# A change to a kernel

A Trainium2 kernel in raw Bass for eight cores. Each change is traced through the code before it is run; then its result is given, and at the end why.

## The inputs

From the reference program:

~~~python
kernel_name = 'mk_conv_preact_d2_conv_nchw8_758457'
_drawn_inputs = setup_inputs
def setup_inputs(seed: int = 0):
    np.random.seed(seed)
    _w = jnp.asarray
    def _rec_inputs():
        import jax
        import jax.numpy as jnp
        _gk = jax.random.key(seed)
        x = 1.508e-05 + 1 * jax.random.normal(jax.random.fold_in(_gk, 1), (8, 8, 1024, 1024), jnp.float32)
        return x
    x = _rec_inputs()
    def _L0_conv_setup():
        import jax, jax.numpy as jnp
        from jax import lax
        import numpy as np
        K = 13
        SIGMA = 6.0
        C = 8
        PAD = K // 2
        def _scipy_gaussian_kernel_2d(kernel_size: int, sigma: float) -> np.ndarray:
            radius = int(4.0 * sigma + 0.5)
            x = np.arange(-radius, radius + 1, dtype=np.float64)
            g1d = np.exp(-0.5 / (sigma * sigma) * x * x)
            g1d /= g1d.sum()
            delta = np.zeros(kernel_size, dtype=np.float64)
            delta[kernel_size // 2] = 1.0
            padded = np.pad(delta, radius, mode='symmetric')
            k1d = np.convolve(padded, g1d, mode='valid')
            k2d = np.outer(k1d, k1d)
            return k2d.astype(np.float32)
        key = jax.random.key(seed)
        x = jax.random.normal(key, (8, C, 1024, 1024), dtype=jnp.float32)
        k2d = _scipy_gaussian_kernel_2d(K, SIGMA)
        w = jnp.tile(jnp.asarray(k2d)[None, None], (C, 1, 1, 1))
        return {'x': x, 'w': w}
    _L0_conv_all = _L0_conv_setup()
    _L0_conv_in = {k: v for k, v in _L0_conv_all.items() if k in ('w', )}
    del _L0_conv_all
    def _L1_conv_setup():
        import jax, jax.numpy as jnp
        import numpy as np
        from jax import lax
        TEMPERATURE = 1.0
        def binarize(w, temperature=TEMPERATURE):
            replace = jnp.clip(w, -1.0, 1.0)
            mean = jnp.mean(jnp.abs(w), axis=(-1, -2, -3), keepdims=True)
            binary = jnp.sign(jnp.clip(w / max(temperature, 0.0), -1.0, 1.0))
            return (lax.stop_gradient(binary - replace) + replace) * mean
        key = jax.random.key(seed)
        k1, k2, k3 = jax.random.split(key, 3)
        x = jax.random.normal(k1, (16, 8, 1024, 1024), dtype=jnp.float32)
        weight = jax.random.normal(k2, (8, 8, 3, 3), dtype=jnp.float32)
        bias = jax.random.normal(k3, (8,), dtype=jnp.float32)
        return {'x': x, 'weight': weight, 'bias': bias}
    _L1_conv_all = _L1_conv_setup()
    _L1_conv_in = {k: v for k, v in _L1_conv_all.items() if k in ('weight', 'bias', )}
    del _L1_conv_all
    return {
        "x": x,
        "L0_conv_w": _L0_conv_in["w"],
        "L1_conv_weight": _L1_conv_in["weight"],
        "L1_conv_bias": _L1_conv_in["bias"],
    }
def setup_inputs(seed=0):
    import zlib
    import numpy as np
    out = dict(_drawn_inputs(seed))
    spreads = {}
    factors = {'L0_conv_w': 24.349}
    for name, (base, spread) in spreads.items():
        noise = np.random.default_rng([zlib.crc32(name.encode()), seed]).standard_normal(out[name].shape)
        drawn = base * np.exp(spread * noise) if base else spread * noise
        out[name] = jnp.asarray(drawn.astype(out[name].dtype))
    for name, factor in factors.items():
        out[name] = (out[name] * factor).astype(out[name].dtype)
    return out
~~~

## The kernel

This version passes the check below. Parts that the changes do not touch are left out, as marked.

~~~python
CORES, C, H, W = 8, 8, 1024, 1024
NCH = C
GROUP_CH = 2
NG = NCH // GROUP_CH
P = 128
K0, PAD0 = 13, 6
RB, CB = 16, 8
A_OUT, J_OUT = H // RB, W // CB
J_IN = J_OUT + 2
CH = CB // 2
P_HALF = RB * CH
SUB = 3
TRIPLES = A_OUT // SUB
A_IN = A_OUT + 1
PARTS = 4
SUM, ALT, BELOW, ABOVE = range(PARTS)
BLK_W = 3 * P
NB = 2 * BLK_W
TAP_SPLIT = (RB - PAD0) * CB
NW = PARTS * BLK_W
XCOLS = A_IN * J_IN
EDGE = (H * W - (A_IN - 2) * RB * (J_IN - 3) * CB) // P
P_T = 8
A_T = SUB * P_T
TILES = -(-TRIPLES // P_T)
CHUNKS = NCH * TILES
GROUP_CHUNKS = GROUP_CH * TILES
STEPS = PARTS * TILES
PIECES = 2 * TILES
PIECE_ROWS = [A_T // 2 * n for n in range(PIECES - 1)]
PIECE_ROWS += [(PIECE_ROWS[-1] + A_IN) // 2, A_IN]
PX = P_T * J_IN
PY = P_T * J_OUT
ROW_ORDER = (1, 2, 0)
NBN = 16
UNIT_STEPS = (1, 2, 3, 2) * 4
WEIGHT_STEP = (8, 5)
RING = 6
LEAD = PARTS
SIGNS_CHUNK = CHUNKS - GROUP_CHUNKS
GSCALE = 16.0
WSCALE = 1024.0
EPS = 1e-5
WIN, STEP = 16, 14
NWIN = (H - WIN) // STEP + 1
UNITS = -(-NWIN // 2)
UN = 8
FIRST_PIECES = ((slice(0, 1), slice(0, CB // 2)), (slice(0, 1), slice(CB // 2, CB)), (slice(1, 2), slice(0, CB)))
def build(nc, xb, edge, band, w0, centre, bias0, band1, band1_edge, w1, bias1, gmask, y1, y2):
    from contextlib import ExitStack
    from concourse import mybir
    F32, F16 = mybir.dt.float32, mybir.dt.float16
    ALU, ACT, AX = mybir.AluOpType, mybir.ActivationFunctionType, mybir.AxisListType
    def after(engine, signal, count):
        if count > 0:
            engine.wait_ge(signal, count)
    with ExitStack() as ctx:
        def sb(name, shape, dt=F32):
            return ctx.enter_context(nc.sbuf_tensor(name, shape, dt))
        def sem(name):
            return ctx.enter_context(nc.semaphore(name))
        acc = ctx.enter_context(nc.psum_tensor("acc", [P, 8, 512], F32))
        xs = [sb(f"x{s}", [P, XCOLS]) for s in range(3)]
        xv = [x[:].rearrange("p (a j) -> p a j", a=A_IN) for x in xs]
        mixed = sb("mixed", [P, 2 * PX])
        halves = sb("halves", [P, RING * 2 * PX], F16)
        hi = [halves[:, (2 * r) * PX:(2 * r + 1) * PX] for r in range(RING)]
        lo = [halves[:, (2 * r + 1) * PX:(2 * r + 2) * PX] for r in range(RING)]
        sides = sb("sides", [P, RING * PX], F16)
        side = [sides[:, r * PX:(r + 1) * PX] for r in range(RING)]
        half_sum, half_alt = sb("half_sum", [P, PY]), sb("half_alt", [P, PY])
        square_buf = sb("square_buf", [P, 2 * PY], F16)
        yst = sb("yst", [P, 2 * SUB * PY])
        bandf = sb("bandf", [P, NB])
        weights = [sb(f"weights{s}", [P, 2 * NW], F16) for s in range(2)]
        whi = [w[:, 0:NW] for w in weights]
        wlo = [w[:, NW:] for w in weights]
        both = [w[:].rearrange("p (h n) -> p h n", h=2) for w in weights]
        ctr = sb("ctr", [P, 2 * P])
        edge_buf = sb("edge_buf", [P, 2 * GROUP_CH * EDGE])
        edges = [edge_buf[:, s * GROUP_CH * EDGE:(s + 1) * GROUP_CH * EDGE] for s in range(2)]
        w0_first, w0_rest = [t.rearrange("p (c k) -> p c k", k=K0 * K0) for t in (
            half_sum[:, 0:GROUP_CH * K0 * K0], yst[:, 0:(NCH - GROUP_CH) * K0 * K0])]
        xbn = sb("xbn", [P, (2 * NBN + 1) * 6])
        mv, wmax, bias_c = sb("mv", [P, 2]), sb("wmax", [P, C]), sb("bias_c", [P, NCH])
        average = sb("average", [P, P])
        act_gate = sb("act_gate", [P, 1])
        vpart, dev, var, root, rroot, twice, rsig, sigma, total = [
            sb(n, [P, 1]) for n in ("vpart", "dev", "var", "root", "rroot", "twice", "rsig", "sigma",
                                    "total")]
        mean, unmean, unmean2 = [sb(n, [P, NG]) for n in ("mean", "unmean", "unmean2")]
        gain = [sb(f"gain{s}", [P, 1]) for s in range(2)]
        wgain = [sb(f"wgain{s}", [P, 1]) for s in range(2)]
        unscale, half_scale, half_unscale, level, unlevel = [
            sb(n, [P, NCH]) for n in ("unscale", "half_scale", "half_unscale", "level", "unlevel")]
        ysum, ysq = sb("ysum", [P, SUB * CHUNKS]), sb("ysq", [P, SUB * CHUNKS])
        last_sum = sb("last_sum", [P, NCH])
        UC = 2 * W
        JP = J_OUT + 2
# ... lines 100 to 111 left out
        mask = sb("mask", [P, NG])
        part_sums = sb("part_sums", [P, 2 * NCH])
        own, own_sums, moments = sb("own", [P, NCH]), sb("own_sums", [P, 2 * NCH]), sb("moments", [P, 2])
        sel = sb("sel", [P, NG])
        mean_x, mean_y, vr, rt, rrt, tw, rs, gain_y, shift_n = [
            sb(n, [P, 1]) for n in ("mean_x", "mean_y", "vr", "rt", "rrt", "tw", "rs", "gain_y", "shift_n")]
        piece_loaded = [[sem(f"piece_loaded{s}_{n}") for n in range(PIECES)] for s in range(3)]
        edge_loaded = [sem(f"edge_loaded{s}") for s in range(2)]
        band_loaded = sem("band_loaded")
        const_loaded, w0_first_loaded, w0_rest_loaded = [
            sem(n) for n in ("const_loaded", "w0_first_loaded", "w0_rest_loaded")]
        signs_loaded = sem("signs_loaded")
        average_ready, act_gate_ready = sem("average_ready"), sem("act_gate_ready")
        wmax_ready, dve_step = sem("wmax_ready"), sem("dve_step")
        part_mean_ready, mean_summed, mean_ready = sem("part_mean_ready"), sem("mean_summed"), sem("mean_ready")
        part_var_ready, var_summed = sem("part_var_ready"), sem("var_summed")
        var_ready, root_ready, gain_ready = sem("var_ready"), sem("root_ready"), sem("gain_ready")
        wgain_ready, centre_added, whi_ready, wlo_ready, weights_ready = (
            sem("wgain_ready"), sem("centre_added"), sem("whi_ready"), sem("wlo_ready"), sem("weights_ready"))
        mixed_ready, centred, last_centred, last_row_ready = (
            sem("mixed_ready"), sem("centred"), sem("last_centred"), sem("last_row_ready"))
        hi_ready, lo_ready = sem("hi_ready"), sem("lo_ready")
        side_ready = [sem(f"side_ready{r}") for r in range(RING)]
        part_done, half_sum_ready, half_alt_ready, shared_ready, rows_ready, squared = (
            sem("part_done"), sem("half_sum_ready"), sem("half_alt_ready"), sem("shared_ready"), sem("rows_ready"),
            sem("squared"))
        y_stored = [sem(f"y_stored{s}") for s in range(2)]
        yin_loaded = [sem(f"yin_loaded{s}") for s in range(UN)]
        signs_ready, sums_ready, sums_done = sem("signs_ready"), sem("sums_ready"), sem("sums_done")
        vr_ready, rt_ready, tables_ready = sem("vr_ready"), sem("rt_ready"), sem("tables_ready")
        u_norm_ready, u_hi_ready, u_lo_ready = sem("u_norm_ready"), sem("u_hi_ready"), sem("u_lo_ready")
        first_hi_ready, first_lo_ready, first_split_ready = (
            sem("first_hi_ready"), sem("first_lo_ready"), sem("first_split_ready"))
        u_split_ready, u_conv_done = sem("u_split_ready"), sem("u_conv_done")
        added = [sem(f"added{s}") for s in range(UN)]
        stored = [sem(f"stored{s}") for s in range(4)]
        def has_last_row(n):
            return n % TILES == TILES - 1
        def triples(n, part):
            q = min(P_T, TRIPLES - P_T * (n % TILES))
            return q + 1 if part in (BELOW, ABOVE) and has_last_row(n) else q
        def part_rows(t, q):
            return t.rearrange("p (a j) -> p a j", j=J_IN)[:, 0:q, :]
        def part_source(n, part):
            q = triples(n, part)
            if part in (SUM, ALT):
                return part_rows(mixed[:, part * PX:(part + 1) * PX], q)
            return x_rows(n, 1 if part == BELOW else 0, q)
        def x_rows(n, d, q):
            a = A_T * (n % TILES) + d
            return xv[n // TILES % 3][:, a:a + SUB * (q - 1) + 1:SUB, :]
        def y_rows(n, i, q):
            s = n % 2
            tile = yst[:, s * SUB * PY:(s + 1) * SUB * PY].rearrange("p (a j) -> p a j", j=J_OUT)
            return tile[:, i:i + SUB * (q - 1) + 1:SUB, :]
        def middle_rows(t, q):
            return t[:, 0:q * J_OUT].rearrange("p (a j) -> p a j", j=J_OUT)
        def sums(part, q):
            banks = acc[:, 2 * part:2 * part + 2, :].rearrange("p b (a j) -> p (b a) j", j=J_OUT)
            return banks[:, 0:q, :]
# ... lines 172 to 174 left out
        def stats_chunk(n):
            return n % GROUP_CHUNKS == GROUP_CHUNKS - 2 and n // GROUP_CHUNKS + 1 < NG
        def own_triples(n, i):
            return len(range(A_T * (n % TILES) + i, min(A_T * (n % TILES + 1), A_OUT), SUB))
        def piece_of(k, n):
            return piece_loaded[k % 3][n], 16 * (k // 3 + 1)
        def tile_stored(n):
            return y_stored[n % 2], 16 * (n // 2 + 1)
        def windows(u):
            return range(min(2, NWIN - 2 * u))
        def unit_added(u):
            return added[u % UN], u // UN + 1
        def unit_stored(u):
            twice = (u % 4 == 0) + (u == UNITS - 1)
            return stored[u % 4], 16 * (u // 4 + 1 + twice)
        block = ctx.enter_context(nc.Block())
        @block.sync
        def _(sp):
            def load_piece(k, n):
                cols = slice(PIECE_ROWS[n] * J_IN, PIECE_ROWS[n + 1] * J_IN)
                sp.dma_start(xs[k % 3][:, cols], xb[k, :, cols]).then_inc(piece_loaded[k % 3][n], 16)
            def load_w0(dst, k0, k1, loaded):
                sp.dma_start(dst, w0[k0:k1].partition_broadcast(P)).then_inc(loaded, 16)
            def load_band(k):
                after(sp, wlo_ready, k)
                sp.dma_start(bandf[:], band[k]).then_inc(band_loaded, 16)
            def load_edge(g):
                sp.dma_start(edges[g % 2], edge[g]).then_inc(edge_loaded[g % 2], 16)
            def stack_side(m):
                r = m % RING
                sp.wait_ge(hi_ready, m + 1)
                sp.dma_start(side[r][0:P_HALF], hi[r][0:P_HALF]).then_inc(side_ready[r], 16)
                sp.wait_ge(lo_ready, m + 1)
                sp.dma_start(side[r][P_HALF:P], lo[r][0:P_HALF]).then_inc(side_ready[r], 16)
            def store_tile(n):
                k, t = divmod(n, TILES)
                s, q = n % 2, RB * A_T * t
                a = min(A_T, A_OUT - A_T * t)
                tile = yst[:, s * SUB * PY:s * SUB * PY + a * J_OUT]
                sp.wait_ge(rows_ready, SUB * (n + 1))
                rows = y1[k:k + 1, q:q + RB * a, :].rearrange("k (a r) w -> (k r) a w", r=RB)
                rows = rows.rearrange("r a (c j) -> r c a j", c=CB)
                rows = rows.rearrange("r c a j -> (r c) a j")
                sp.dma_start(rows, tile.rearrange("p (a j) -> p a j", a=a)).then_inc(y_stored[s], 16)
            def load_unit(u):
                s = u % UN
                if u >= UN:
                    sp.wait_ge(*unit_added(u - UN))
                for w in windows(u):
                    q = STEP * (2 * u + w)
                    sp.dma_start(yin[s][:, w * W:(w + 1) * W],
                                 y1[:, q:q + WIN, :].rearrange("c q w -> q c w")).then_inc(yin_loaded[s], 16)
            def store_unit(u):
# ... lines 228 to 237 left out
                else:
                    for half in range(2):
                        cols = slice(half * W // 2, (half + 1) * W // 2)
                        sp.wait_ge(added[u % UN], u // UN + 1 + half)
                        sp.dma_start(y2[q:H, :, cols].rearrange("r c e -> (r c) e"),
                                     out[C:P, cols]).then_inc(stored[u % 4], 16)
            for n in range(PIECES):
                load_piece(0, n)
# ... lines 246 to 249 left out
            load_band(0)
            sp.dma_start(ctr[:], centre).then_inc(const_loaded, 16)
            sp.dma_start(bias_c[:], bias0).then_inc(const_loaded, 16)
            load_w0(w0_rest, GROUP_CH, NCH, w0_rest_loaded)
            for n in range(PIECES - LEAD):
                load_piece(2, n)
            LEAD_U = 6
            FIRST_UNITS = [PARTS * CHUNKS - back for back in (6, 5, 3, 2)]
            for m in range(-LEAD, PARTS * CHUNKS):
# ... lines 259 to 262 left out
                if m in FIRST_UNITS:
                    sp.wait_ge(*tile_stored(CHUNKS - TILES))
                    load_unit(FIRST_UNITS.index(m))
                if ahead < CHUNKS:
# ... lines 267 to 293 left out
            for s in range(4):
                sp.wait_ge(*unit_stored(UNITS - 4 + (s - UNITS) % 4))
        @block.gpsimd
        def _(pool):
            def mix(n, part):
                q = triples(n, ALT)
                one, two = {SUM: (1, 2), ALT: (2, 1), BELOW: (3, 1), ABOVE: (0, 2)}[part]
                if part == SUM:
                    k, t = divmod(n, TILES)
                    for i in range(2 * t, min(2 * t + 3, PIECES)):
                        pool.wait_ge(*piece_of(k, i))
                if part in (SUM, ALT):
                    after(pool, lo_ready, PARTS * (n - 1) + part + 1)
                else:
                    pool.wait_ge(mixed_ready, PARTS * n + part)
                nc.gpsimd.tensor_tensor(part_source(n, part)[:, 0:q, :], x_rows(n, one, q), x_rows(n, two, q),
                                        ALU.add if part == SUM else ALU.subtract).then_inc(mixed_ready, 1)
            def add_halves(n):
                q = triples(n, ALT)
                total = middle_rows(half_alt, q)
                pool.wait_ge(half_alt_ready, n + 1)
                nc.gpsimd.tensor_tensor(total, total, middle_rows(half_sum, q), ALU.add).then_inc(shared_ready, 1)
            nc.gpsimd.memset(average[:], 1.0 / P).then_inc(average_ready, 1)
            for n in range(CHUNKS):
                mix(n, SUM)
                mix(n, ALT)
                if n % GROUP_CHUNKS == 0:
                    pool.wait_ge(part_mean_ready, n // GROUP_CHUNKS + 1)
                mix(n, BELOW)
                if n >= 2:
                    add_halves(n - 2)
                mix(n, ABOVE)
            add_halves(CHUNKS - 2)
            add_halves(CHUNKS - 1)
        @block.tensor
        def _(pe):
            def average_means(g):
                pe.wait_ge(part_mean_ready, g + 1)
                nc.tensor.matmul(mean_of_all, average[:], mv[:, 0:1], start=True, stop=True).then_inc(mean_summed, 1)
            def average_vars(g):
                pe.wait_ge(part_var_ready, g + 1)
                nc.tensor.matmul(var_of_all, average[:], vpart[:], start=True, stop=True).then_inc(var_summed, 1)
            pe.wait_ge(average_ready, 1)
            average_means(0)
            average_vars(0)
            for m in range(PARTS * CHUNKS):
                n, part = divmod(m, PARTS)
                k, r, q = n // TILES, m % RING, triples(n, part)
                if stats_chunk(n) and part == ALT:
                    pe.wait_ge(rows_ready, SUB * (n - 1) + BELOW)
                    average_means(n // GROUP_CHUNKS + 1)
                if stats_chunk(n) and part == BELOW:
                    pe.wait_ge(rows_ready, SUB * n)
                    average_vars(n // GROUP_CHUNKS + 1)
                if part == SUM:
                    after(pe, half_sum_ready, n)
                    pe.wait_ge(weights_ready, 2 * k + 1)
                elif part == ALT:
                    after(pe, half_alt_ready, n)
                    after(pe, rows_ready, SUB * (n - 1) + 1 if n >= 1 else 0)
                    pe.wait_ge(weights_ready, 2 * k + 2)
                elif n >= 1:
                    pe.wait_ge(rows_ready, SUB * (n - 1) + part)
# ... lines 357 to 428 left out
        def _(act):
            def take_root(g):
                act.wait_ge(var_ready, g + 1)
                nc.scalar.activation(root[:], var[:], ACT.Sqrt).then_inc(root_ready, 1)
            def centre_sum(n):
                g = n // GROUP_CHUNKS
                act.wait_ge(mixed_ready, PARTS * n + SUM + 1)
                act.wait_ge(mean_ready, g + 1)
                src = part_source(n, SUM)
                nc.scalar.activation(src, src, ACT.Identity, bias=unmean2[:, g:g + 1]).then_inc(centred, 1)
            def centre_last_rows(n):
                k, g = n // TILES, n // GROUP_CHUNKS
                rows = xv[k % 3][:, A_IN - 2:A_IN, :]
                nc.scalar.activation(rows, rows, ACT.Identity, bias=unmean[:, g:g + 1]).then_inc(last_centred, 1)
                act.wait_ge(last_centred, k + 1)
            def high_part(m):
# ... lines 445 to 454 left out
                nc.scalar.activation(part_rows(hi[m % RING], triples(n, part)), part_source(n, part), ACT.Identity,
                                     scale=gain[g % 2][:]).then_inc(hi_ready, 1)
            def copy_half_sum(n):
                k, q = n // TILES, triples(n, SUM)
                act.wait_ge(part_done, PARTS * n + SUM + 1)
                if n >= 1:
                    act.wait_ge(shared_ready, n)
                    act.wait_ge(rows_ready, SUB * (n - 1) + 1)
                nc.scalar.activation(middle_rows(half_sum, q), sums(SUM, q), ACT.Identity, bias=level[:, k:k + 1],
                                     scale=half_scale[:, k:k + 1]).then_inc(half_sum_ready, 1)
            def copy_half_alt(n):
                k, q = n // TILES, triples(n, ALT)
                act.wait_ge(part_done, PARTS * n + ALT + 1)
                after(act, rows_ready, SUB * n)
                nc.scalar.activation(middle_rows(half_alt, q), sums(ALT, q), ACT.Identity,
                                     scale=half_scale[:, k:k + 1]).then_inc(half_alt_ready, 1)
            def finish_last_row(n):
                k, q = n // TILES, triples(n, ABOVE)
                act.wait_ge(part_done, PARTS * n + ABOVE + 1)
                act.wait_ge(rows_ready, SUB * n + 1)
                nc.scalar.activation(y_rows(n, 0, q)[:, q - 1, :], sums(ABOVE, q)[:, q - 1, :], ACT.Identity,
                                     bias=level[:, k:k + 1], scale=unscale[:, k:k + 1],
                                     accum_out=last_sum[:, k:k + 1]).then_inc(last_row_ready, 1)
            def square_rows(n, i):
                k, q, done = n // TILES, own_triples(n, i), SUB * n + ROW_ORDER.index(i)
                junk = square_buf[:, done % 2 * PY:done % 2 * PY + q * J_OUT].rearrange("p (a j) -> p a j", j=J_OUT)
                act.wait_ge(rows_ready, done + 1)
                after(act, squared, done - 1)
                nc.scalar.activation(junk, y_rows(n, i, q), ACT.Square, bias=unlevel[:, k:k + 1],
                                     accum_out=ysq[:, done:done + 1]).then_inc(squared, 1)
            def high_weights(k):
                act.wait_ge(wgain_ready, k + 1)
                act.wait_ge(centre_added, k + 1)
                after(act, part_done, STEPS * (k - 1))
                nc.scalar.activation(whi[k % 2][:, NB:], bandf[:], ACT.Identity,
                                     scale=wgain[k % 2][:]).then_inc(whi_ready, 1)
            act.wait_ge(act_gate_ready, 1)
            nc.scalar.activation(act_gate[:], act_gate[:], ACT.Sqrt)
            take_root(0)
            centre_sum(0)
            high_part(0)
            high_weights(0)
            for m in range(1, LEAD):
                high_part(m)
            for n in range(CHUNKS):
                k, t = divmod(n, TILES)
                g, tile = divmod(n, GROUP_CHUNKS)
                for part in range(PARTS):
                    m = PARTS * n + part
                    if m + LEAD < PARTS * CHUNKS:
                        if part == SUM:
                            centre_sum(n + 1)
                        high_part(m + LEAD)
                    if part == ALT:
                        copy_half_sum(n)
                        if n >= 1:
                            square_rows(n - 1, 2)
                    if part == BELOW:
                        copy_half_alt(n)
                        if n >= 1:
                            square_rows(n - 1, 0)
                    if k + 1 < NCH and m % STEPS == WEIGHT_STEP[(k + 1) % GROUP_CH] + 1:
                        high_weights(k + 1)
                    if part == SUM and n >= 1:
                        square_rows(n - 1, 1)
                        if has_last_row(n - 1):
                            finish_last_row(n - 1)
                    if part == BELOW and tile == GROUP_CHUNKS - 2 and g + 1 < NG:
                        take_root(g + 1)
            square_rows(CHUNKS - 1, 1)
            square_rows(CHUNKS - 1, 2)
            finish_last_row(CHUNKS - 1)
            square_rows(CHUNKS - 1, 0)
            def split_unit(u):
                v = u % UN
                nw = len(windows(u))
                act.wait_ge(yin_loaded[v], 32 * (u // UN) + 16 * nw)
                if u == 2:
                    act.wait_ge(first_lo_ready, 3)
                else:
                    act.wait_ge(u_lo_ready, u - 2)
                nc.scalar.activation(u_nrm[u % 2][:, 0:nw * W], yin[v][:, 0:nw * W], ACT.Identity, bias=shift_n[:],
                                     scale=gain_y[:]).then_inc(u_norm_ready, 1)
                if u >= 4:
                    act.wait_ge(*unit_added(u - 4))
                act.wait_ge(u_norm_ready, u - 1)
                nc.scalar.activation(u_parts[u % 4][:, 0:nw, 0, :, 1:1 + J_OUT],
                                     u_nrm[u % 2].rearrange("p (w c j) -> p w c j", w=2, c=CB)[:, 0:nw],
                                     ACT.Identity).then_inc(u_hi_ready, 1)
            def first_high(u, ws, cs, ready):
                dst = u_parts[u][:, ws, 0, cs, 1:1 + J_OUT]
                src = yin[u].rearrange("p (w c j) -> p w c j", c=CB, j=J_OUT)[:, ws, cs]
                nc.scalar.activation(dst, src, ACT.Identity, bias=shift_n[:], scale=gain_y[:]).then_inc(ready, 1)
            def window_borders(u, w, lows, ready):
                dst = u_parts[u][:, w]
                act.wait_ge(first_lo_ready, lows)
                nc.scalar.activation(dst[:, :, CB - 1, 0:1], dst[:, :, 0, 1:2], ACT.Identity)
                nc.scalar.activation(dst[:, :, 0, J_OUT + 1:J_OUT + 2],
                                     dst[:, :, CB - 1, J_OUT:J_OUT + 1], ACT.Identity).then_inc(ready, 1)
            def borders(u):
                dst = u_parts[u % 4][:, 0:len(windows(u))]
                act.wait_ge(u_lo_ready, u)
                nc.scalar.activation(dst[:, :, :, CB - 1, 0:1], dst[:, :, :, 0, 1:2], ACT.Identity)
                nc.scalar.activation(dst[:, :, :, 0, J_OUT + 1:J_OUT + 2],
                                     dst[:, :, :, CB - 1, J_OUT:J_OUT + 1], ACT.Identity).then_inc(u_split_ready, 1)
            act.wait_ge(vr_ready, 1)
            nc.scalar.activation(rt[:], vr[:], ACT.Sqrt, scale=-1.0).then_inc(rt_ready, 1)
            act.wait_ge(tables_ready, 1)
            act.wait_ge(yin_loaded[0], 32)
# ... lines 564 to 574 left out
        def _(dve):
            steps = [0]
            def link(ins):
                steps[0] += 1
                ins.then_inc(dve_step, 1)
                dve.wait_ge(dve_step, steps[0])
            def x_stats(g, start, stop):
                for unit in range(start, stop):
                    c, n = divmod(unit, NBN)
                    k = GROUP_CH * g + c
                    a0, a1 = 1 + 4 * n, min(1 + 4 * (n + 1), A_IN - 1)
                    for i in range(PIECES):
                        if (a0 if n else 0) <= PIECE_ROWS[i] < a1:
                            dve.wait_ge(*piece_of(k, i))
                    last = nc.vector.bn_stats(xbn[:, unit * 6:(unit + 1) * 6], xv[k % 3][:, a0:a1, 1:J_IN - 2])
                    if unit == GROUP_CH * NBN - 1:
                        link(last)
            def edge_stats(g):
                dve.wait_ge(edge_loaded[g % 2], 16 * (g // 2 + 1))
                nc.vector.bn_stats(xbn[:, 2 * NBN * 6:], edges[g % 2])
            def x_mean_parts(g):
                nc.vector.bn_aggr(mv[:], xbn[:]).then_inc(part_mean_ready, 1)
            def x_var_parts(g):
                dve.wait_ge(mean_summed, g + 1)
                link(nc.vector.tensor_tensor(dev[:], mean_of_all, mv[:, 0:1], ALU.subtract))
                nc.vector.tensor_scalar(vpart[:], dev[:], dev[:], mv[:, 1:2], ALU.mult,
                                        ALU.add).then_inc(part_var_ready, 1)
                nc.vector.tensor_scalar(unmean2[:, g:g + 1], mean_of_all, -2.0, None, ALU.mult)
                nc.vector.tensor_scalar(unmean[:, g:g + 1], mean_of_all, -1.0, None, ALU.mult)
                nc.vector.tensor_scalar(mean[:, g:g + 1], mean_of_all, 1.0, None, ALU.mult).then_inc(mean_ready, 1)
                dve.wait_ge(mean_ready, g + 1)
            def x_gain(g):
                dve.wait_ge(var_summed, g + 1)
                nc.vector.tensor_scalar(var[:], var_of_all, 1.0, EPS, ALU.mult, ALU.add).then_inc(var_ready, 1)
                dve.wait_ge(root_ready, g + 1)
                link(nc.vector.reciprocal(rroot[:], root[:]))
                link(nc.vector.tensor_scalar(twice[:], var[:], rroot[:], root[:], ALU.mult, ALU.add))
                nc.vector.tensor_scalar(sigma[:], twice[:], 0.5, None, ALU.mult)
                link(nc.vector.reciprocal(rsig[:], twice[:]))
                nc.vector.tensor_scalar(gain[g % 2][:], rsig[:], 2.0 * GSCALE, None, ALU.mult).then_inc(gain_ready, 1)
                dve.wait_ge(gain_ready, g + 1)
            def largest_weight(src, k0, k1, loaded):
                dve.wait_ge(loaded, 16)
                nc.vector.tensor_reduce(wmax[:, k0:k1], src, AX.X, ALU.max,
                                        apply_absolute_value=True).then_inc(wmax_ready, 1)
            def weight_scale(k):
                g = k // GROUP_CH
                link(nc.vector.tensor_scalar(total[:], wmax[:, k:k + 1], sigma[:], 1.0 / WSCALE, ALU.add, ALU.mult))
                nc.vector.reciprocal(wgain[k % 2][:], total[:]).then_inc(wgain_ready, 1)
                nc.vector.tensor_scalar(level[:, k:k + 1], mean[:, g:g + 1], bias_c[:, k:k + 1], None, ALU.add)
                for scale, factor in ((unscale, 1.0), (half_scale, 0.5), (half_unscale, -0.5)):
                    nc.vector.tensor_scalar(scale[:, k:k + 1], total[:], factor / GSCALE, None, ALU.mult)
                nc.vector.tensor_scalar(unlevel[:, k:k + 1], mean[:, g:g + 1], bias_c[:, k:k + 1], -1.0,
                                        ALU.add, ALU.mult)
                dve.wait_ge(wgain_ready, k + 1)
            def add_centre(k):
                dve.wait_ge(band_loaded, 16 * (k + 1))
                bands = bandf[:].rearrange("p (t b o) -> p t b o", t=2, b=3)
                taps = ctr[:].rearrange("p (b o) -> p b o", b=2)
                for part, cols in ((ABOVE, slice(0, TAP_SPLIT)), (BELOW, slice(TAP_SPLIT, P))):
                    f = bands[:, part - BELOW, 0:2, cols]
                    last = nc.vector.scalar_tensor_tensor(out=f, in0=taps[:, :, cols], scalar=sigma[:], in1=f,
                                                          op0=ALU.mult, op1=ALU.add)
                last.then_inc(centre_added, 1)
            def low_weights(k):
                dve.wait_ge(whi_ready, k + 1)
                nc.vector.scalar_tensor_tensor(out=wlo[k % 2][:, NB:], in0=bandf[:], scalar=wgain[k % 2][:],
                                               in1=whi[k % 2][:, NB:], op0=ALU.mult,
                                               op1=ALU.subtract).then_inc(wlo_ready, 1)
            def mix_weights(k):
                dve.wait_ge(wlo_ready, k + 1)
                for part, op in ((SUM, ALU.add), (ALT, ALU.subtract)):
                    t0, t1, out = [both[k % 2][:, :, i * BLK_W:(i + 1) * BLK_W] for i in (ABOVE, BELOW, part)]
                    nc.vector.tensor_tensor(out, t0, t1, op).then_inc(weights_ready, 1)
            def low_half(m):
                n, part = divmod(m, PARTS)
                g, q = n // GROUP_CHUNKS, triples(n, part)
                dve.wait_ge(hi_ready, m + 1)
                nc.vector.scalar_tensor_tensor(out=part_rows(lo[m % RING], q), in0=part_source(n, part),
                                               scalar=gain[g % 2][:], in1=part_rows(hi[m % RING], q), op0=ALU.mult,
                                               op1=ALU.subtract).then_inc(lo_ready, 1)
            def finish_rows(n, i, part, scale, rest):
                k, q, done = n // TILES, triples(n, ALT), SUB * n + ROW_ORDER.index(i)
                dve.wait_ge(part_done, PARTS * n + part + 1)
                nc.vector.scalar_tensor_tensor(out=y_rows(n, i, q), in0=sums(part, q), scalar=scale[:, k:k + 1],
                                               in1=middle_rows(rest, q), op0=ALU.mult, op1=ALU.add,
                                               accum_out=ysum[:, done:done + 1]).then_inc(rows_ready, 1)
            def finish_middle(n):
                dve.wait_ge(half_alt_ready, n + 1)
                if n >= 2:
                    dve.wait_ge(squared, SUB * (n - 1))
                    dve.wait_ge(*tile_stored(n - 2))
                finish_rows(n, 1, ALT, half_unscale, half_sum)
            def finish_outer(n, i, part):
                dve.wait_ge(shared_ready, n + 1)
                if part == ABOVE and has_last_row(n):
                    dve.wait_ge(last_row_ready, n // TILES + 1)
                finish_rows(n, i, part, unscale, half_alt)
            def prepare_signs():
                dve.wait_ge(signs_loaded, 16 * 5)
                for raw, plus in ((b1f, pos), (edge1[:], edge_pos[:])):
                    link(nc.vector.tensor_scalar(plus, raw, 0.0, None, ALU.is_gt))
                    link(nc.vector.tensor_scalar(raw, raw, 0.0, None, ALU.is_lt))
                nc.vector.tensor_tensor(edge_pos[:], edge_pos[:], edge1[:], ALU.subtract)
                link(nc.vector.tensor_tensor(sign[:], pos, b1f, ALU.subtract))
                rows = sign[:].rearrange("p (t r c) -> p t r c", t=3, r=WIN)[:, :, 0:WIN:WIN - 1, :]
                nc.vector.tensor_tensor(rows, rows, edge_pos[:].rearrange("p (t r c) -> p t r c", t=3, r=2), ALU.add)
                link(nc.vector.tensor_reduce(wabs[:], w1s[:], AX.X, ALU.add, apply_absolute_value=True))
                nc.vector.tensor_scalar(oscale[:], wabs[:], 1.0 / (C * 9 * GSCALE), None, ALU.mult).then_inc(signs_ready, 1)
            def own_group():
                for c in range(GROUP_CH):
                    nc.vector.tensor_scalar(own[:, c::GROUP_CH], mask[:], float(P) / (GROUP_CH * H * W), None, ALU.mult)
                link(nc.vector.tensor_tensor(sel[:], mean[:], mask[:], ALU.mult))
                link(nc.vector.tensor_reduce(mean_x[:], sel[:], AX.X, ALU.add))
                link(nc.vector.tensor_tensor(mean_x[:], mean_x[:], bias_p[:], ALU.add))
            def tables():
# ... lines 691 to 697 left out
                nc.vector.tensor_reduce(part_sums[:, NCH:], ysq[:].rearrange("p (k t) -> p k t", k=NCH), AX.X,
                                        ALU.add).then_inc(sums_ready, 1)
                dve.wait_ge(sums_done, 1)
                for half in range(2):
# ... lines 702 to 705 left out
                link(nc.vector.scalar_tensor_tensor(out=vr[:], in0=moments[:, 0:1], scalar=moments[:, 0:1],
                                                    in1=moments[:, 1:2], op0=ALU.mult, op1=ALU.subtract))
                nc.vector.tensor_scalar(vr[:], vr[:], 0.0, -EPS, ALU.min, ALU.add).then_inc(vr_ready, 1)
                nc.vector.tensor_scalar(mean_y[:], moments[:, 0:1], mean_x[:], None, ALU.add)
                dve.wait_ge(rt_ready, 1)
# ... lines 711 to 715 left out
                nc.vector.tensor_scalar(shift_n[:], mean_y[:], rs[:], 2.0 * GSCALE, ALU.mult,
                                        ALU.mult).then_inc(tables_ready, 1)
            def low_windows(u, ws, cs, ready):
                src = u_nrm[u % 2].rearrange("p (w c j) -> p w c j", w=2, c=CB)[:, ws, cs]
                dst = u_parts[u % 4]
                nc.vector.tensor_tensor(dst[:, ws, 1, cs, 1:1 + J_OUT], src, dst[:, ws, 0, cs, 1:1 + J_OUT],
                                        ALU.subtract).then_inc(ready, 1)
            def normalise_windows(u, ws):
                cols = slice(ws.start * W, ws.stop * W)
                link(nc.vector.tensor_scalar(u_nrm[u][:, cols], yin[u][:, cols], gain_y[:], shift_n[:],
                                             ALU.mult, ALU.add))
            def u_low_half(u):
                dve.wait_ge(u_hi_ready, u)
                low_windows(u, slice(0, len(windows(u))), slice(0, CB), u_lo_ready)
            def add_banks(u, b0, b1):
                cols = slice(b0 * W // 2, b1 * W // 2)
                bank = 4 * (u % 2)
                nc.vector.scalar_tensor_tensor(
                    out=yout[u % 4][:, cols], in0=acc[:, bank + b0:bank + b1, :].rearrange("p b e -> p (b e)"),
                    scalar=oscale[:], in1=yin[u % UN][:, cols], op0=ALU.mult, op1=ALU.add).then_inc(added[u % UN], 1)
            nc.vector.memset(act_gate[:], 1.0).then_inc(act_gate_ready, 1)
            x_stats(0, 0, NBN)
            edge_stats(0)
            x_stats(0, NBN, GROUP_CH * NBN)
            x_mean_parts(0)
            x_var_parts(0)
            largest_weight(w0_first, 0, GROUP_CH, w0_first_loaded)
            x_gain(0)
            dve.wait_ge(wmax_ready, 1)
            dve.wait_ge(const_loaded, 16 * 2)
            weight_scale(0)
            add_centre(0)
            low_half(0)
            low_weights(0)
            mix_weights(0)
            for m in range(1, LEAD):
                if m == BELOW:
                    largest_weight(w0_rest, GROUP_CH, NCH, w0_rest_loaded)
                    dve.wait_ge(wmax_ready, 2)
                low_half(m)
            for n in range(CHUNKS):
                k, t = divmod(n, TILES)
                g, tile = divmod(n, GROUP_CHUNKS)
                for part in range(PARTS):
                    m = PARTS * n + part
                    if part == SUM and n >= 1:
                        finish_outer(n - 1, 2, BELOW)
                    if part == ALT and n >= 1:
                        finish_outer(n - 1, 0, ABOVE)
                    if part == ABOVE:
                        finish_middle(n)
                    if m + LEAD < PARTS * CHUNKS:
                        low_half(m + LEAD)
                    if g + 1 < NG:
                        step = PARTS * tile + part
                        if step < len(UNIT_STEPS):
                            if step == PARTS * TILES - 1:
                                edge_stats(g + 1)
                            x_stats(g + 1, sum(UNIT_STEPS[:step]), sum(UNIT_STEPS[:step + 1]))
                        if tile == GROUP_CHUNKS - 2:
                            if part == SUM:
                                x_mean_parts(g + 1)
                            if part == ALT:
                                x_var_parts(g + 1)
                            if part == BELOW:
                                x_gain(g + 1)
                    if k + 1 < NCH:
                        if m % STEPS == WEIGHT_STEP[(k + 1) % GROUP_CH]:
                            weight_scale(k + 1)
                            add_centre(k + 1)
                        if m % STEPS == WEIGHT_STEP[(k + 1) % GROUP_CH] + 1:
                            low_weights(k + 1)
                            mix_weights(k + 1)
                    if (n, part) == (SIGNS_CHUNK + 1, SUM):
                        prepare_signs()
                    if (n, part) == (SIGNS_CHUNK + 2, SUM):
                        own_group()
            finish_outer(CHUNKS - 1, 2, BELOW)
            finish_outer(CHUNKS - 1, 0, ABOVE)
            tables()
            dve.wait_ge(tables_ready, 1)
            dve.wait_ge(yin_loaded[0], 32)
            for n, (ws, cs) in enumerate(FIRST_PIECES):
                if cs.start == 0:
                    normalise_windows(0, ws)
                dve.wait_ge(first_hi_ready, n + 1)
                low_windows(0, ws, cs, first_lo_ready)
            dve.wait_ge(yin_loaded[1], 32)
            normalise_windows(1, slice(0, 2))
            u_low_half(1)
            for n in (CHUNKS - 2, CHUNKS - 1):
# ... lines 807 to 819 left out
def layouts(x, w0, w1, bias):
# ... lines 821 to 830 left out
    half, r, c4, part, bj, ro, co = np.meshgrid(*[np.arange(n) for n in (2, RB, CH, 2, 3, RB, CB)], indexing="ij")
# ... lines 832 to 848 left out
    return {
        "xb": blocks.reshape(CORES, NCH, P, XCOLS), "edge": edge.reshape(CORES, NG, P, GROUP_CH * EDGE),
        "band": band, "w0": w0.reshape(C, K0 * K0), "centre": centre,
        "bias0": np.tile(bias, (P, 1)), "band1": band1.reshape(P, 3 * P), "band1_edge": band1_edge.reshape(P, 3 * 2 * C),
        "w1": np.tile(w1.reshape(C, C * 9), (WIN, 1)), "bias1": np.tile(bias.reshape(C, 1), (WIN, 1)),
        "gmask": gmask,
    }
def kernel(x, L0_conv_w, L1_conv_weight, L1_conv_bias):
# ... lines 857 to 864 left out
    for name, a in laid.items():
# ... lines 866 to 868 left out
        args.append(nc.dram_tensor("in_" + name, one.shape, mybir.dt.from_np(one.dtype), kind="ExternalInput").ap())
    F32 = mybir.dt.float32
    y1 = nc.dram_tensor("y1", (C, H, W), F32, kind="Internal").ap()
    y2 = nc.dram_tensor("y2", (H, C, W), F32, kind="ExternalOutput").ap()
# ... lines 873 to 877 left out
~~~

## The check

Each version is built for the chip and then run in the instruction-level simulator with its race detector on. The run must end, and the outputs must be finite and agree with the reference within bounds. A version can fail by a data race, a semaphore race, a deadlock, NaN or inf, wrong values, a read of memory that it has not written, or a refusal by the build. The simulator fills memory that was never written with NaN and refuses most reads of bytes that still belong to an earlier tile.

## Change 1, to the kernel above

~~~diff
--- before.py
+++ after.py
@@ -76,7 +76,7 @@
         whi = [w[:, 0:NW] for w in weights]
         wlo = [w[:, NW:] for w in weights]
         both = [w[:].rearrange("p (h n) -> p h n", h=2) for w in weights]
-        ctr = sb("ctr", [P, 2 * P])
+        ctr, sigma_taps = sb("ctr", [P, 2 * P]), sb("sigma_taps", [P, 2 * P])
         edge_buf = sb("edge_buf", [P, 2 * GROUP_CH * EDGE])
         edges = [edge_buf[:, s * GROUP_CH * EDGE:(s + 1) * GROUP_CH * EDGE] for s in range(2)]
         w0_first, w0_rest = [t.rearrange("p (c k) -> p c k", k=K0 * K0) for t in (
@@ -128,6 +128,7 @@
         var_ready, root_ready, gain_ready = sem("var_ready"), sem("root_ready"), sem("gain_ready")
         wgain_ready, centre_added, whi_ready, wlo_ready, weights_ready = (
             sem("wgain_ready"), sem("centre_added"), sem("whi_ready"), sem("wlo_ready"), sem("weights_ready"))
+        taps_ready, band_scaled = sem("taps_ready"), sem("band_scaled")
         mixed_ready, centred, last_centred, last_row_ready = (
             sem("mixed_ready"), sem("centred"), sem("last_centred"), sem("last_row_ready"))
         hi_ready, lo_ready = sem("hi_ready"), sem("lo_ready")
@@ -313,16 +314,45 @@
                 total = middle_rows(half_alt, q)
                 pool.wait_ge(half_alt_ready, n + 1)
                 nc.gpsimd.tensor_tensor(total, total, middle_rows(half_sum, q), ALU.add).then_inc(shared_ready, 1)
+            def add_centre(k):
+                pool.wait_ge(wgain_ready, k + 1)
+                pool.wait_ge(band_loaded, 16 * (k + 1))
+                bands = bandf[:].rearrange("p (t b o) -> p t b o", t=2, b=3)
+                if k % GROUP_CH == 0:
+                    nc.gpsimd.tensor_scalar(sigma_taps[:], ctr[:], sigma[:], None, ALU.mult).then_inc(taps_ready, 1)
+                    pool.wait_ge(taps_ready, k // GROUP_CH + 1)
+                taps = sigma_taps[:].rearrange("p (b o) -> p b o", b=2)
+                for part, cols in ((ABOVE, slice(0, TAP_SPLIT)), (BELOW, slice(TAP_SPLIT, P))):
+                    f = bands[:, part - BELOW, 0:2, cols]
+                    last = nc.gpsimd.tensor_tensor(f, f, taps[:, :, cols], ALU.add)
+                last.then_inc(centre_added, 1)
+            def low_weights(k):
+                pool.wait_ge(whi_ready, k + 1)
+                nc.gpsimd.tensor_tensor(wlo[k % 2][:, NB:], bandf[:], whi[k % 2][:, NB:],
+                                        ALU.subtract).then_inc(wlo_ready, 1)
+            def mix_weights(k):
+                pool.wait_ge(wlo_ready, k + 1)
+                for part, op in ((SUM, ALU.add), (ALT, ALU.subtract)):
+                    t0, t1, out = [both[k % 2][:, :, i * BLK_W:(i + 1) * BLK_W] for i in (ABOVE, BELOW, part)]
+                    nc.gpsimd.tensor_tensor(out, t0, t1, op).then_inc(weights_ready, 1)
             nc.gpsimd.memset(average[:], 1.0 / P).then_inc(average_ready, 1)
             for n in range(CHUNKS):
+                k, t = divmod(n, TILES)
                 mix(n, SUM)
                 mix(n, ALT)
+                if t == 0:
+                    if k == 0:
+                        add_centre(k)
+                    low_weights(k)
+                    mix_weights(k)
                 if n % GROUP_CHUNKS == 0:
                     pool.wait_ge(part_mean_ready, n // GROUP_CHUNKS + 1)
                 mix(n, BELOW)
                 if n >= 2:
                     add_halves(n - 2)
                 mix(n, ABOVE)
+                if t == TILES - 1 and k + 1 < NCH:
+                    add_centre(k + 1)
             add_halves(CHUNKS - 2)
             add_halves(CHUNKS - 1)
         @block.tensor
@@ -486,8 +516,10 @@
                 act.wait_ge(wgain_ready, k + 1)
                 act.wait_ge(centre_added, k + 1)
                 after(act, part_done, STEPS * (k - 1))
-                nc.scalar.activation(whi[k % 2][:, NB:], bandf[:], ACT.Identity,
-                                     scale=wgain[k % 2][:]).then_inc(whi_ready, 1)
+                nc.scalar.activation(bandf[:], bandf[:], ACT.Identity,
+                                     scale=wgain[k % 2][:]).then_inc(band_scaled, 1)
+                act.wait_ge(band_scaled, k + 1)
+                nc.scalar.activation(whi[k % 2][:, NB:], bandf[:], ACT.Identity).then_inc(whi_ready, 1)
             act.wait_ge(act_gate_ready, 1)
             nc.scalar.activation(act_gate[:], act_gate[:], ACT.Sqrt)
             take_root(0)
@@ -513,7 +545,7 @@
                         copy_half_alt(n)
                         if n >= 1:
                             square_rows(n - 1, 0)
-                    if k + 1 < NCH and m % STEPS == WEIGHT_STEP[(k + 1) % GROUP_CH] + 1:
+                    if k + 1 < NCH and m % STEPS == WEIGHT_STEP[0]:
                         high_weights(k + 1)
                     if part == SUM and n >= 1:
                         square_rows(n - 1, 1)
@@ -627,25 +659,6 @@
                 nc.vector.tensor_scalar(unlevel[:, k:k + 1], mean[:, g:g + 1], bias_c[:, k:k + 1], -1.0,
                                         ALU.add, ALU.mult)
                 dve.wait_ge(wgain_ready, k + 1)
-            def add_centre(k):
-                dve.wait_ge(band_loaded, 16 * (k + 1))
-                bands = bandf[:].rearrange("p (t b o) -> p t b o", t=2, b=3)
-                taps = ctr[:].rearrange("p (b o) -> p b o", b=2)
-                for part, cols in ((ABOVE, slice(0, TAP_SPLIT)), (BELOW, slice(TAP_SPLIT, P))):
-                    f = bands[:, part - BELOW, 0:2, cols]
-                    last = nc.vector.scalar_tensor_tensor(out=f, in0=taps[:, :, cols], scalar=sigma[:], in1=f,
-                                                          op0=ALU.mult, op1=ALU.add)
-                last.then_inc(centre_added, 1)
-            def low_weights(k):
-                dve.wait_ge(whi_ready, k + 1)
-                nc.vector.scalar_tensor_tensor(out=wlo[k % 2][:, NB:], in0=bandf[:], scalar=wgain[k % 2][:],
-                                               in1=whi[k % 2][:, NB:], op0=ALU.mult,
-                                               op1=ALU.subtract).then_inc(wlo_ready, 1)
-            def mix_weights(k):
-                dve.wait_ge(wlo_ready, k + 1)
-                for part, op in ((SUM, ALU.add), (ALT, ALU.subtract)):
-                    t0, t1, out = [both[k % 2][:, :, i * BLK_W:(i + 1) * BLK_W] for i in (ABOVE, BELOW, part)]
-                    nc.vector.tensor_tensor(out, t0, t1, op).then_inc(weights_ready, 1)
             def low_half(m):
                 n, part = divmod(m, PARTS)
                 g, q = n // GROUP_CHUNKS, triples(n, part)
@@ -744,10 +757,7 @@
             dve.wait_ge(wmax_ready, 1)
             dve.wait_ge(const_loaded, 16 * 2)
             weight_scale(0)
-            add_centre(0)
             low_half(0)
-            low_weights(0)
-            mix_weights(0)
             for m in range(1, LEAD):
                 if m == BELOW:
                     largest_weight(w0_rest, GROUP_CH, NCH, w0_rest_loaded)
@@ -782,10 +792,6 @@
                     if k + 1 < NCH:
                         if m % STEPS == WEIGHT_STEP[(k + 1) % GROUP_CH]:
                             weight_scale(k + 1)
-                            add_centre(k + 1)
-                        if m % STEPS == WEIGHT_STEP[(k + 1) % GROUP_CH] + 1:
-                            low_weights(k + 1)
-                            mix_weights(k + 1)
                     if (n, part) == (SIGNS_CHUNK + 1, SUM):
                         prepare_signs()
                     if (n, part) == (SIGNS_CHUNK + 2, SUM):
~~~

### Trace

1. The diff, hunk by hunk.
 - An SBUF tile `sigma_taps` [128, 256] F32 is added, 1 KiB per partition.
 - Semaphores `taps_ready` and `band_scaled` are added.
 - Pool gains `add_centre`, `low_weights` and `mix_weights`, which touch `sigma_taps`, `bandf`, `wlo`, `both`, `centre_added`, `wlo_ready` and `weights_ready`. Pool's loop calls them at `t == 0` and at `t == TILES - 1`.
 - ACT's `high_weights` scales `bandf` in place, then casts it to `whi`.
 - ACT's call moves to `m % STEPS == WEIGHT_STEP[0]`.
 - DVE loses the three definitions, their start-up calls and their calls in the loop. `weight_scale(k + 1)` stays where it was.

2. Constants. A_OUT = 1024/16 = 64, TRIPLES = 21, P_T = 8, TILES = 3, CHUNKS = 24, GROUP_CHUNKS = 6, STEPS = 12, LEAD = 4, WEIGHT_STEP = (8, 5). Channel k owns chunks 3k to 3k+2.

3. New operands. `nc.gpsimd.tensor_scalar(sigma_taps[:], ctr[:], sigma[:], ...)` and the `tensor_tensor` calls use SBUF only, so the Trainium skill's rule that GpSimd cannot touch PSUM is kept. `ctr` arrives by DMA; Pool has no wait on `const_loaded`. Pool does `wait_ge(wgain_ready, k + 1)`, and DVE passes `dve.wait_ge(const_loaded, 16 * 2)` before `weight_scale(0)` raises that semaphore. `sigma` precedes it in the same way, through the `link` waits in `x_gain`. Both reads are covered.

4. Start-up, k = 0. Can Pool stall for ever at `add_centre(0)` in chunk 0? It has done `mix(0, SUM)` and `mix(0, ALT)`. It needs `wgain_ready` 1 and `band_loaded` 16.
 - DVE reaches `weight_scale(0)` through statistics, `mean_summed`, `var_summed`, `root_ready` and `wmax_ready`. From Pool these need only `average_ready`, which comes first on Pool.
 - ACT then runs `centre_sum(0)` (`mixed_ready` 1, present), `high_part(0)` and `high_weights(0)` (`centre_added` 1).
 - Pool goes on with `low_weights(0)` at `whi_ready` 1 and `mix_weights(0)` at `wlo_ready` 1, then `mix(0, BELOW)`. ACT's `high_part(2)` needs that mix only after `high_weights(0)`.
 
 Start-up drains.

5. Order on the weight buffers. In place, `bandf` is written by Pool, then ACT (after `centre_added`), read by ACT (after `band_scaled`), and read by Pool (after `whi_ready`). The reload waits on `wlo_ready` k in `load_band`, after the last reader. `add_centre`'s two adds write disjoint columns, 0:80 of one block set and 80:128 of the other. The reuse of `whi`/`wlo` slot k % 2 is held by `after(act, part_done, STEPS * (k - 1))`, and Pool's writes follow `whi_ready`. The arithmetic, wgain·band minus its fp16 rounding, is the former value apart from rounding. Nothing races here.

6. k + 1 = 1. Pool calls `add_centre(1)` at the end of chunk 2 and waits for `wgain_ready` 2. DVE's `weight_scale(1)` runs at m % 12 = 5, so m = 5, chunk 1, part ALT. Before it, DVE does `finish_outer(0, 2, BELOW)` and `finish_outer(0, 0, ABOVE)`, each with `dve.wait_ge(shared_ready, n + 1)` = 1. The first increment comes from `add_halves(0)`, which Pool issues in loop n = 2 between BELOW and ABOVE, ahead of `add_centre(1)`. This transition is free.
 ACT's `high_weights(1)` now sits at m = 8, after `centre_sum(3)`, which needs `mix(3, SUM)`. Pool issues that mix after `add_centre(1)` and before `low_weights(1)`, so ACT can arrive and raise `whi_ready` 2.

7. k + 1 = 2, the first even case. Is the later `weight_scale` still reachable while Pool stands at `add_centre(2)`?
 - Pool: `if t == TILES - 1 and k + 1 < NCH: add_centre(k + 1)` fires at n = 5 (k = 1, t = 2). It blocks on `pool.wait_ge(wgain_ready, 3)`.
 - DVE: `weight_scale(2)` is due when `m % STEPS == WEIGHT_STEP[0]` = 8, with k = 1, so m = 12 + 8 = 20, which is chunk 5, part SUM.
 - In the same DVE iteration, earlier in program order, stands `if part == SUM and n >= 1: finish_outer(n - 1, 2, BELOW)`, that is `finish_outer(4, 2, BELOW)`. Its first line is `dve.wait_ge(shared_ready, 5)`.
 - `shared_ready` rises only in Pool's `add_halves`. Pool's loop calls `add_halves(n - 2)`: n = 2 gives chunk 0, n = 3 chunk 1, n = 4 chunk 2, n = 5 chunk 3. At the end of loop 5 the semaphore is at most 4.
 - `add_halves(4)`, the fifth increment, is in loop n = 6, behind `add_centre(2)`.
 
 Pool therefore waits for `wgain_ready` 3 from DVE, while DVE waits for `shared_ready` 5 from Pool. Both streams are in program order, so no timing avoids it.

8. Could another increment open the cycle? `wgain_ready` is raised only in `weight_scale`, whose calls are `weight_scale(0)` and the one in the loop; by then it stands at 2. The printed `shared_ready` increment is the single one in `add_halves`. Parts of `convolve`, `high_part`, `split_unit`, `store_unit`, `tables`, `kernel` and `layouts` are left out; the printed lines already place both waits on the two streams. Before the change Pool had no wait on `wgain_ready`, so it went straight on to loop 6 and `add_halves(4)`.

9. Does something else stop the run before m = 20? DVE's `x_gain(1)` at chunk 4, part BELOW, takes `var_summed` from PE and `root_ready` from ACT. PE's `average_vars(1)` waits for `rows_ready` 12, the rows of chunk 3, which use `shared_ready` 4 from `add_halves(3)` in Pool loop 5, ahead of the blocked point. For channel 1, `mix_weights(1)` is issued in Pool loop 3, so PE's `weights_ready` 3 and 4 are met. Work up to chunk 4 proceeds, and the stop falls at the pair in step 7.

10. Weighing. Start-up and the transition to channel 1 hold, and the `bandf` and weight hand-overs are ordered. The transition to channel 2 closes a two-engine cycle on every schedule: Pool in `add_centre(2)`, DVE in `finish_outer(4, 2, BELOW)`. ACT then stalls for `mix(6, SUM)` and PE stalls behind it. The forecast is a deadlock, met before any output is written in full.

Verdict before the run: it deadlocks (chance of passing: 2 in 100).

### Result

The version deadlocked.

~~~text
DeadlockException: Deadlock detected!
simulate(): machine quiescent with 5 timeline(s) still parked — deadlock:
  Core 0: PL waits for DVE, DVE waits for PL.
  Core 0: PL is stuck at I-846 (EventSemaphore, just before kernel.py:322): wgain_ready (Sem137) is 2 and must be >= 3. DVE I-5903 (Reciprocal, kernel.py:655) would add 1, but comes 4 instructions after I-5897, where DVE is stuck; 5 more instructions would add to it.
  Core 0: DVE is stuck at I-5897 (EventSemaphore, just before kernel.py:672): shared_ready (Sem159) is 4 and must be >= 5. PL I-867 (TensorTensor, kernel.py:316) would add 1, but comes 13 instructions after I-846, where PL is stuck; 19 more instructions would add to it.
  Core 0: ACT is stuck at I-4580 (EventSemaphore, just before kernel.py:468): mixed_ready (Sem144) is 24 and must be >= 25. PL I-855 (TensorTensor, kernel.py:310) would add 1, but comes 6 instructions after I-846, where PL is stuck; 71 more instructions would add to it.
  Core 0: PE is stuck at I-1597 (EventSemaphore, just before kernel.py:401): rows_ready (Sem160) is 13 and must be >= 14. DVE I-5898 (TensorScalarPtr, kernel.py:672) would add 1, but comes 1 instruction after I-5897, where DVE is stuck; 58 more instructions would add to it.
  Core 0: SP is stuck at I-196 (DMACopy, kernel.py:207): hi_ready (Sem148) is 24 and must be >= 25. ACT I-4585 (Activation, kernel.py:485) would add 1, but comes 3 instructions after I-4580, where ACT is stuck; 71 more instructions would add to it.
~~~

## Trying a fix

Step 7 found it: Pool in add_centre(2) waits for wgain_ready 3 (it is 2), while DVE in finish_outer(4, 2, BELOW) waits for shared_ready 5 (it is 4). ACT, PE and SP stall behind. Pool must issue add_halves(4) before add_centre(2).

~~~diff
--- before.py
+++ after.py
@@ -341,9 +341,4 @@
                 mix(n, SUM)
                 mix(n, ALT)
-                if t == 0:
-                    if k == 0:
-                        add_centre(k)
-                    low_weights(k)
-                    mix_weights(k)
                 if n % GROUP_CHUNKS == 0:
                     pool.wait_ge(part_mean_ready, n // GROUP_CHUNKS + 1)
@@ -351,7 +346,9 @@
                 if n >= 2:
                     add_halves(n - 2)
+                if t == 0:
+                    add_centre(k)
+                    low_weights(k)
+                    mix_weights(k)
                 mix(n, ABOVE)
-                if t == TILES - 1 and k + 1 < NCH:
-                    add_centre(k + 1)
             add_halves(CHUNKS - 2)
             add_halves(CHUNKS - 1)
~~~

In loop 6 Pool now issues add_halves(4) before add_centre(2), so DVE reaches weight_scale(2). Also mix(6, SUM) comes first, so ACT and DVE can pass high_part(24) and low_half(24). Channels 4 and 6 repeat this; odd channels need only earlier work. Counts and buffers are unchanged. The risk is the left-out placement of load_band on SP, which may meet the later wlo_ready; the dependencies of the weight work all lie earlier, so a pass is likely. Chance of passing: 85 in 100.

The patched version passed the check.

The run confirms that Pool gets past the change to channel 2, the first of the channel-group changes, and that the outputs agree with the reference within bounds; the patched version was not run on a chip. The patch cures the cycle and keeps the weight work on Pool. `mix(n, ABOVE)` at `t == 0` waits behind that work. Moving start-up and odd channels was not needed, nor is "must issue" strict: by the printed lines `weight_scale(2)` at m = 18 or 19, after `x_gain(1)`, would also open the cycle. The forecast on SP rests on left-out lines.

## Why change 1 failed

The rule comes from the code: each stream passes its waits in program order, so an engine cannot give an increment that stands behind a wait whose own increment needs it. Before the change `add_centre` ran on DVE and Pool had no `wgain_ready` wait. A chip would hang too (not run); the Trainium skill's page on hangs lists unsatisfiable semaphore waits as a cause.

The trace in hindsight. The forecast was right, and step 7 decided it.

Step 10 has one misleading clause, "PE stalls behind it", said of ACT. PE is parked on `rows_ready`, and the increment is due from DVE directly, from the row step behind DVE's own stuck wait.

Step 8's list of functions with parts left out is wrong in one name: `split_unit` is printed whole. No printed kernel line names `convolve`, so that entry cannot be checked. Neither bears on the verdict.

The lines that place both waits were all printed.

To carry over. When work moves to another engine and gains a wait on the old engine, list, at each trip, the waits the old engine passes before its increment, and check that none needs, directly or through a third engine, an increment the new engine issues after its own wait. Here `low_half(24)`, also ahead of `weight_scale(2)`, needs `mix(6, SUM)` through ACT, so moving `add_halves(4)` alone would not have been enough. Do this for every entry of a step table such as `WEIGHT_STEP`, since here 5 was free and 8 closed the cycle.
